# A change to a kernel

A Trainium2 kernel in raw Bass. Each change is traced through the code before it is run; then its result is given, and at the end why.

## The inputs

From the reference program:

~~~python
kernel_name = 'mk_xattn_ffn_d1_seqx_r4_2f1d88'
~~~

The reference program's inputs, by name, type and shape:

~~~text
x: float32 [32, 128, 256]
ctx_1024: float32 [32, 128, 256]
L0_xattn_w_proj: float32 [256, 256]
L0_xattn_b_proj: float32 [256]
L0_ffn_Wr: float32 [8, 256]
L0_ffn_br: float32 [8]
L0_ffn_W1: float32 [8, 1024, 256]
L0_ffn_b1: float32 [8, 1024]
L0_ffn_W2: float32 [8, 256, 1024]
L0_ffn_b2: float32 [8, 256]
~~~

## The kernel

This version passes the check below.

~~~python
from contextlib import ExitStack
import concourse.bass as bass
from concourse import mybir
P = 128
D = 256
H = 16
DH = D // H
PAIRS = H // 2
NB = 32
TOK = NB * P
E = 8
F = 1024
KC = D // P
FC = F // P
TILES = TOK // P + E - 1
REGION = TOK + P
SPARE = E * REGION
ROW = D + 16
NOWHERE = 1.0e6
SCALE = 1.0 / DH ** 0.5
EPS = 1e-5
F32 = mybir.dt.float32
F32R = mybir.dt.float32r
BF16 = mybir.dt.bfloat16
I32 = mybir.dt.int32
U32 = mybir.dt.uint32
ALU = mybir.AluOpType
ACT = mybir.ActivationFunctionType
AX = mybir.AxisListType
CONST_COLS = {}
CONST_WIDTH = 0
for _name, _n in (("ident", P), ("before", P), ("region", E), ("taken_first", E), ("count_back", E), ("pad_row", E), ("expert", E),
                  ("full_rows", TOK // P), ("tile", TILES), ("tile_row", TILES), ("minus_hi", 1), ("lane", 1), ("power", 1), ("round", 1),
                  ("part0", 1), ("part1", 1), ("part2", 1)):
    CONST_COLS[_name] = (CONST_WIDTH, CONST_WIDTH + _n)
    CONST_WIDTH += _n
RING = (("p2", 1), ("p3", 1), ("p0", 0), ("p1", 0), ("q_a", -1), ("q_b", -1), ("n", 3), ("o", 1))
UNROLL = 4
FIRST_A, LAST_A = -5, NB + 4
LOOP_A = (2, 7)
FIRST_F, LAST_F = -3, TILES + 1
LOOP_F = (1, 9)
def uses_before(step):
    return sum(1 for s in range(FIRST_A, step) for _, lag in RING if 0 <= s - lag < NB)
STEADY = uses_before(UNROLL * LOOP_A[0]) - len(RING) * UNROLL * LOOP_A[0]
class Step:
    def __init__(self, round_, place, count):
        self.round, self.place, self.count = round_, place, count
        self.fixed = isinstance(round_, int)
        self.number = UNROLL * round_ + place
    def has(self, lag, least=0):
        return not self.fixed or least <= self.number - lag < self.count
    def item(self, lag):
        return self.number - lag
    def side(self, lag, n=2):
        return (self.place - lag) % n
    def turn(self, lag, n=2):
        return UNROLL // n * self.round + (self.place - lag) // n
    def ring(self, name, back=0):
        at = [n for n, _ in RING].index(name)
        if not self.fixed:
            return self.number * len(RING) + (STEADY - back * len(RING) + at)
        s = self.number - back
        return uses_before(s) + sum(1 for _, lag in RING[:at] if 0 <= s - lag < NB)
    def bank(self, name):
        if self.fixed:
            return self.ring(name) % 2
        return (STEADY + [n for n, _ in RING].index(name)) % 2
def walk(engine, first, last, loop, count, body):
    for s in range(first, UNROLL * loop[0]):
        body(Step(s // UNROLL, s % UNROLL, count))
    with engine.Fori(loop[0], loop[1]) as round_:
        for place in range(UNROLL):
            body(Step(round_, place, count))
    for s in range(UNROLL * loop[1], last + 1):
        body(Step(s // UNROLL, s % UNROLL, count))
def spread(ap, axis, n):
    names = [f"a{i}" for i in range(len(ap.shape))]
    inner = names[:axis] + [f"(o {names[axis]})"] + names[axis + 1:]
    out = names[:axis] + ["o", names[axis]] + names[axis + 1:]
    v = ap.rearrange(" ".join(inner) + " -> " + " ".join(out), o=1)
    shape = list(v.shape)
    shape[axis] = n
    return v.to_broadcast(shape)
def repeat_last(ap, n):
    names = [f"a{i}" for i in range(len(ap.shape))]
    v = ap.rearrange(" ".join(names[:-1] + [f"({names[-1]} o)"]) + " -> " + " ".join(names + ["o"]), o=1)
    return v.to_broadcast(list(ap.shape) + [n])
def build(nc, x, ctx_rows, ctx_heads, w_proj_t, b_proj, wr_t, b_r, experts, b1_cols, b2, consts, out):
    routed = nc.dram_tensor("routed", (SPARE + P, ROW), F32).ap()
    x_rows = x.rearrange("b t d -> (b t) d")
    out_rows = out.rearrange("b t d -> (b t) d")
    with ExitStack() as ctx:
        def sb(name, shape, dt, where=None):
            return (where or ctx).enter_context(nc.sbuf_tensor(name, shape, dt))
        def sem(name):
            return ctx.enter_context(nc.semaphore(name))
        def sems(name):
            return [sem(f"{name}{i}") for i in range(2)]
        psum_s = [ctx.enter_context(nc.psum_tensor(f"scores{h}", [P, PAIRS, P], F32)) for h in range(2)]
        psum_r = [ctx.enter_context(nc.psum_tensor(f"transfer{i}", [P, 512], F32)) for i in range(2)]
        psum_m = [ctx.enter_context(nc.psum_tensor(f"sums{i}", [P, 512], F32)) for i in range(2)]
        cst = sb("cst", [P, CONST_WIDTH], F32)
        def const(name):
            a, b = CONST_COLS[name]
            return cst[:, a:b]
        ident = const("ident")
        before = sb("before", [P, P], BF16)
        ones_bf = sb("ones_bf", [P, P], BF16)
        b_proj_parts = sb("b_proj_parts", [P, D], BF16)
        w_proj_sb = sb("w_proj_sb", [P, KC, D], F32)
        wr_sb = sb("wr_sb", [P, KC, E], F32)
        b1_sb = sb("b1_sb", [P, E, FC], F32)
        w_sb = sb("w_sb", [P, 4 * E, F], F32)
        taken = sb("taken", [P, E], BF16)
        pad = sb("pad", [P, ROW], F32)
        consts_in = sem("consts_in")
        consts_set = sem("consts_set")
        experts_in = sem("experts_in")
        spare_written = sem("spare_written")
        x_in, row_out = ([sem(f"{n}{i}") for i in range(4)] for n in ("x_in", "row_out"))
        k_in, v_in, xr_in = sems("k_in"), sems("v_in"), sems("xr_in")
        stats1, root1, shift1, norm1 = sem("stats1"), sem("root1"), sem("shift1"), sem("norm1")
        q_lo = sem("q_lo")
        k_neg, k_split, k_ready = sem("k_neg"), sem("k_split"), sem("k_ready")
        scores_done = sems("scores_done")
        row_max = sem("row_max")
        shifted_done = sems("shifted_done")
        ring_full, ring_read = sem("ring_full"), sem("ring_read")
        pv_done, pv_read, back_done = sem("pv_done"), sem("pv_read"), sem("back_done")
        recip_done, o_done = sem("recip_done"), sem("o_done")
        proj_done, x2_done = sem("proj_done"), sem("x2_done")
        stats2, root2, shift2, norm2 = sem("stats2"), sem("root2"), sem("shift2"), sem("norm2")
        logits_done, logits_read = sem("logits_done"), sem("logits_read")
        choice, hot_done = sem("choice"), sem("hot_done")
        rank_done, taken_done, place, place_done = sem("rank_done"), sem("taken_done"), sem("place"), sem("place_done")
        number_set = sem("number_set")
        CHAIN = 3
        CONSTS_IN = 16 * 6
        CONSTS_SET = 7
        NUMBERS = 9
        SMALL = 384
        QUAD = 4
        a = ExitStack()
        with a:
            b_proj_sb = sb("b_proj_sb", [P, D], F32, a)
            b_r_sb = sb("b_r_sb", [P, E], F32, a)
            x_sb = [sb(f"x_sb{i}", [P, D], F32, a) for i in range(4)]
            xn = sb("xn", [P, D], F32, a)
            q_parts = [sb(f"q_parts{i}", [P, H, 2, 2, DH], F32, a) for i in range(2)]
            q_t = sb("q_t", [P, PAIRS, P], F32R, a)
            k_raw = [sb(f"k_raw{i}", [P, PAIRS, P], F32, a) for i in range(2)]
            k_parts = [sb(f"k_parts{i}", [P, PAIRS, P], F32R, a) for i in range(2)]
            k_t = sb("k_t", [P, PAIRS, 2, P], F32R, a)
            shifted = [sb(f"shifted{i}", [P, PAIRS, P], F32, a) for i in range(2)]
            p_t = sb("p_t", [P, H, P], F32, a)
            v_one = [sb(f"v_one{i}", [P, H, DH + 1], F32, a) for i in range(2)]
            xr_sb = [sb(f"xr_sb{i}", [P, D], F32, a) for i in range(2)]
            pv_t = sb("pv_t", [P, H // QUAD, P], F32, a)
            o_sb = sb("o_sb", [P, H, DH], F32, a)
            o_t = sb("o_t", [P, KC, P], F32, a)
            row = [sb(f"row{i}", [P, ROW], F32, a) for i in range(4)]
            x2n = sb("x2n", [P, D], F32, a)
            x2n_t = sb("x2n_t", [P, KC, P], F32, a)
            st1, st2 = sb("st1", [P, 6], F32, a), sb("st2", [P, 6], F32, a)
            mv1, mv2 = ([sb(f"mv{n}{i}", [P, 2], F32, a) for i in range(2)] for n in (1, 2))
            ve1, ve2 = ([sb(f"ve{n}{i}", [P, 1], F32, a) for i in range(2)] for n in (1, 2))
            rs1, rs2 = ([sb(f"rs{n}{i}", [P, 1], F32, a) for i in range(2)] for n in (1, 2))
            nm1, nm2 = ([sb(f"nm{n}{i}", [P, 1], F32, a) for i in range(2)] for n in (1, 2))
            smax = sb("smax", [P, H], F32, a)
            recip = sb("recip", [P, H], F32, a)
            logits = sb("logits", [P, E], F32, a)
            top = sb("top", [P, E], F32, a)
            top_at = sb("top_at", [P, E], U32, a)
            top_f = sb("top_f", [P, 1], F32, a)
            hot = [sb(f"hot{i}", [P, E], BF16, a) for i in range(2)]
            spot_x = sb("spot_x", [P, E], F32, a)
            spot_f = sb("spot_f", [P, 1], F32, a)
            spot_i = [sb(f"spot_i{i}", [P, 1], U32, a) for i in range(4)]
            block = a.enter_context(nc.Block())
            @block.sync
            def _(sp):
                sp.dma_start(cst[:, :], consts).then_inc(consts_in, 16)
                def step(s):
                    if s.has(-1, 1):
                        sp.wait_ge(scores_done[1], s.item(-1))
                    elif s.has(-1):
                        sp.wait_ge(consts_set, CONSTS_SET)
                    elif s.has(0):
                        sp.wait_ge(pv_done, s.item(0) - 1)
                    if s.has(0):
                        p = s.side(0)
                        sp.dma_start(v_one[p][:, :, :].rearrange("p h e -> p (h e)"), ctx_rows[bass.ds(s.item(0) * P, P), :]).then_inc(v_in[p], 16)
                    if s.has(-1):
                        p = s.side(-1)
                        sp.wait_ge(k_split, s.item(-1) + 1)
                        for h in range(2):
                            sp.dma_start(k_t[64 * h:64 * h + 64, :, h, :].bitcast(F32), k_parts[p][64 * h:64 * h + 64, :, :].bitcast(F32)).then_inc(k_ready, 16)
                    if s.has(-5):
                        p = s.side(-5, 4)
                        if s.has(-5, 4):
                            sp.wait_ge(norm1, s.item(-5) - 3)
                        sp.dma_start(x_sb[p][:, :], x_rows[bass.ds(s.item(-5) * P, P), :]).then_inc(x_in[p], 16)
                    if s.has(1):
                        p = s.side(1)
                        if s.has(1, 2):
                            sp.wait_ge(x2_done, s.item(1) - 1)
                        sp.dma_start(xr_sb[p][:, :], x_rows[bass.ds(s.item(1) * P, P), :]).then_inc(xr_in[p], 16)
                    if s.has(-4):
                        p = s.side(-4)
                        if s.has(-4, 2):
                            sp.wait_ge(k_split, s.item(-4) - 1)
                        for h in range(2):
                            sp.dma_start(k_raw[p][64 * h:64 * h + 64, :, :],
                                         spread(ctx_heads[bass.ds(s.item(-4), 1), h].rearrange("b d j s -> (b d) (j s)"), 0, 4)
                                         ).then_inc(k_in[p], 16)
                    if s.has(0):
                        sp.dma_start(w_sb[:, bass.ds(s.item(0), 1), :].rearrange("p c f -> p (c f)"),
                                     experts[bass.ds(s.item(0), 1)].rearrange("c p f -> (c p) f")).then_inc(experts_in, 16)
                walk(sp, FIRST_A, LAST_A, (LOOP_A[0], LOOP_A[1] - 1), NB, step)
            @block.gpsimd
            def _(pool):
                pool.memset(pad[:, :], 0.0).then_inc(number_set, 1)
                for p in range(4):
                    pool.memset(row[p][:, D:ROW], 0.0).then_inc(number_set, 1)
                pool.wait_ge(consts_in, CONSTS_IN)
                pool.wait_ge(number_set, 5)
                pool.memset(pad[:, D:D + 1], NOWHERE).then_inc(consts_set, 1)
                for p in range(4):
                    pool.tensor_scalar(row[p][:, D:D + 1], const("lane"), float((p - UNROLL) * P), None, ALU.add).then_inc(number_set, 1)
                def step(s):
                    if s.has(3):
                        p = s.side(3)
                        pool.wait_ge(stats2, CHAIN * (s.item(3) + 1))
                        if s.has(3, 2):
                            pool.wait_ge(norm2, s.item(3) - 1)
                        pool.tensor_tensor(rs2[p][:, :], ve2[p][:, :], const("power"), ALU.pow).then_inc(root2, 1)
                    if s.has(-3):
                        q = s.side(-3)
                        pool.wait_ge(stats1, CHAIN * (s.item(-3) + 1))
                        if s.has(-3, 2):
                            pool.wait_ge(norm1, s.item(-3) - 1)
                        pool.tensor_tensor(rs1[q][:, :], ve1[q][:, :], const("power"), ALU.pow).then_inc(root1, 1)
                    if s.has(3):
                        pool.wait_ge(root2, s.item(3) + 1)
                    if s.has(-3):
                        pool.wait_ge(root1, s.item(-3) + 1)
                    if s.has(3):
                        r = s.side(3, 4)
                        if s.has(3, 4):
                            pool.wait_ge(row_out[r], 16 * s.turn(3, 4))
                        else:
                            pool.wait_ge(number_set, 6 + r)
                        pool.tensor_tensor(row[r][:, D:D + 1], row[r][:, D:D + 1], const("round"), ALU.add).then_inc(number_set, 1)
                        pool.tensor_scalar(nm2[p][:, :], mv2[p][:, 0:1], rs2[p][:, 0:1], -1.0, ALU.mult, ALU.mult).then_inc(shift2, 1)
                    if s.has(-3):
                        pool.tensor_scalar(nm1[q][:, :], mv1[q][:, 0:1], rs1[q][:, 0:1], -1.0, ALU.mult, ALU.mult).then_inc(shift1, 1)
                    if s.has(-2):
                        p = s.side(-2)
                        pool.wait_ge(k_neg, s.item(-2) + 1)
                        pool.tensor_tensor(k_parts[p][:, :, :], k_raw[p][:, :, :], k_parts[p][:, :, :].bitcast(F32), ALU.add
                                           ).then_inc(k_split, 1)
                        pool.wait_ge(norm1, s.item(-2) + 1)
                        lo = [q_parts[p][:, :, c, 1, :] for c in range(2)]
                        hi = [q_parts[p][:, :, c, 0, :] for c in range(2)]
                        x_heads = xn[:, :].rearrange("p (h d) -> p h d", h=H)
                        pool.tensor_tensor(lo[0], x_heads, hi[0], ALU.subtract).then_inc(q_lo, 1)
                    if s.has(5):
                        pool.wait_ge(number_set, NUMBERS + s.item(5) + 1)
                        pool.wait_ge(place_done, s.item(5) + 1)
                    if s.has(-2):
                        pool.tensor_tensor(lo[1], x_heads, hi[1], ALU.subtract).then_inc(q_lo, 1)
                    if s.has(5):
                        r = s.side(5, 4)
                        pool.indirect_dma_start(
                            out=routed, out_offset=bass.IndirectOffsetOnAxis(ap=spot_i[r][:, 0:1], axis=0),
                            in_=row[r][:, :], in_offset=None).then_inc(row_out[r], 16)
                walk(pool, FIRST_A, LAST_A, LOOP_A, NB, step)
                for p in range(4):
                    pool.wait_ge(row_out[p], 16 * (NB // 4))
                pool.wait_ge(spare_written, 16)
            @block.scalar
            def _(act):
                act.dma_start(b_proj_sb[:, :], spread(b_proj, 0, P)).then_inc(consts_in, 16)
                act.dma_start(w_proj_sb[:, :, :], w_proj_t.rearrange("(c p) n -> p c n", p=P)).then_inc(consts_in, 16)
                act.dma_start(wr_sb[:, :, :], wr_t.rearrange("(c p) n -> p c n", p=P)).then_inc(consts_in, 16)
                act.dma_start(b_r_sb[:, :], spread(b_r, 0, P)).then_inc(consts_in, 16)
                act.dma_start(b1_sb[:, :, :], b1_cols).then_inc(consts_in, 16)
                act.wait_ge(consts_set, CONSTS_SET)
                act.dma_start(routed[SPARE:SPARE + P, :], pad[:, :]).then_inc(spare_written, 16)
                def read_ring(s, name, out, func, scale=1.0):
                    n = s.ring(name)
                    act.wait_ge(ring_full, n + 1)
                    src = psum_r[s.bank(name)][:, 0:out.free_size()]
                    if len(out.shape) == 3:
                        src = src.rearrange("p (c t) -> p c t", c=out.shape[1])
                    act.activation(out, src, func, scale=scale).then_inc(ring_read, 1)
                def step(s):
                    if s.has(1):
                        for n in range(2, 4):
                            read_ring(s, f"p{n}", p_t[:, 4 * n:4 * n + 4, :], ACT.Exp, scale=SCALE)
                    if s.has(3):
                        p, r = s.side(3), s.side(3, 4)
                        act.wait_ge(shift2, s.item(3) + 1)
                        if s.has(3, 1) and not s.has(1):
                            act.wait_ge(ring_full, s.ring("n", 1) + 1)
                        act.activation(x2n[:, :], row[r][:, 0:D], ACT.Identity, bias=nm2[p][:, 0:1], scale=rs2[p][:, 0:1]).then_inc(norm2, 1)
                    if s.has(-2):
                        p, r = s.side(-2), s.side(-2, 4)
                        act.wait_ge(shift1, s.item(-2) + 1)
                        if s.has(-2, 2) and not s.has(1):
                            act.wait_ge(ring_full, s.ring("q_b", 1) + 1)
                        act.activation(q_parts[p][:, :, :, 0, :].bitcast(F32R),
                                       spread(x_sb[r][:, :].rearrange("p (h d) -> p h d", h=H), 2, 2),
                                       ACT.Identity, bias=nm1[p][:, 0:1], scale=rs1[p][:, 0:1])
                        if s.has(-2, 1) and not s.has(3):
                            act.wait_ge(q_lo, 2 * s.item(-2))
                        act.activation(xn[:, :], x_sb[r][:, :], ACT.Identity, bias=nm1[p][:, 0:1], scale=rs1[p][:, 0:1]).then_inc(norm1, 1)
                    if s.has(1):
                        act.wait_ge(pv_done, s.item(1) + 1)
                        act.activation(pv_t[:, :, :], psum_m[0][:, :].rearrange("p (g t) -> p g t", t=P), ACT.Copy).then_inc(pv_read, 1)
                    if s.has(0):
                        for n in range(2):
                            read_ring(s, f"p{n}", p_t[:, 4 * n:4 * n + 4, :], ACT.Exp, scale=SCALE)
                    if s.has(-1):
                        for n, name in enumerate(("q_a", "q_b")):
                            read_ring(s, name, q_t[:, 4 * n:4 * n + 4, :], ACT.Copy)
                    if s.has(3):
                        read_ring(s, "n", x2n_t[:, :, :], ACT.Copy)
                    if s.has(1):
                        read_ring(s, "o", o_t[:, :, :], ACT.Copy)
                    if s.has(-3):
                        p = s.side(-3)
                        act.wait_ge(k_in[p], 32 * (s.turn(-3) + 1))
                        if s.has(-3, 2) and not s.has(1):
                            act.wait_ge(k_ready, 32 * (s.item(-3) - 1))
                        act.activation(k_parts[p][:, :, :], k_raw[p][:, :, :], ACT.Copy, scale=const("minus_hi")).then_inc(k_neg, 1)
                walk(act, FIRST_A, LAST_A, LOOP_A, NB, step)
            @block.tensor
            def _(pe):
                pe.wait_ge(consts_in, CONSTS_IN)
                pe.wait_ge(consts_set, CONSTS_SET)
                def transposes(s, name, parts):
                    n = s.ring(name)
                    if not s.fixed or n >= 2:
                        pe.wait_ge(ring_read, n - 1)
                    for c, part in enumerate(parts):
                        last = pe.transpose(psum_r[s.bank(name)][:, P * c:P * c + P], part, ident)
                    last.then_inc(ring_full, 1)
                def scores(s, half):
                    if s.has(-1, 1) and half == 1:
                        pe.wait_ge(shifted_done[half], s.item(-1))
                    for j in range(PAIRS // 2):
                        pair = PAIRS // 2 * half + j
                        last = pe.matmul(psum_s[half][:, 2 * j:2 * j + 2, :], q_t[:, pair, :], k_t[:, pair, :, :],
                                         start=True, stop=True)
                    last.then_inc(scores_done[half], 1)
                def step(s):
                    small = psum_m[1][:, SMALL:SMALL + 2 * E]
                    if s.has(1):
                        if not s.has(0):
                            pe.wait_ge(shifted_done[1], s.item(1) + 1)
                        for n in range(2, 4):
                            transposes(s, f"p{n}", [shifted[1][:, 4 * n - 8 + j, :] for j in range(4)])
                    if s.has(2):
                        pe.wait_ge(ring_read, s.ring("o", 1) + 1)
                        pe.matmul(psum_m[1][:, 0:D], ones_bf[:, :], b_proj_parts[:, :], start=True, stop=False)
                        for c in range(KC):
                            last = pe.matmul(psum_m[1][:, 0:D], o_t[:, c, :], w_proj_sb[:, c, :], start=False, stop=(c == KC - 1))
                        last.then_inc(proj_done, 1)
                    if s.has(1):
                        b = s.item(1)
                        pe.wait_ge(ring_read, s.ring("p3") + 1)
                        pe.wait_ge(v_in[s.side(1)], 16 * (s.turn(1) + 1))
                        for h in range(H):
                            j, g = h % QUAD, h // QUAD
                            last = pe.matmul(psum_m[0][32 * j:32 * j + DH + 1, P * g:P * g + P], v_one[s.side(1)][:, h, :], p_t[:, h, :],
                                             start=True, stop=True)
                        last.then_inc(pv_done, 1)
                    if s.has(0):
                        pe.wait_ge(shifted_done[0], s.item(0) + 1)
                        for n in range(2):
                            transposes(s, f"p{n}", [shifted[0][:, 4 * n + j, :] for j in range(4)])
                    if s.has(1):
                        pe.wait_ge(pv_read, s.item(1) + 1)
                        if s.has(4):
                            pe.wait_ge(logits_read, s.item(4) + 1)
                        elif s.has(2):
                            pe.wait_ge(x2_done, s.item(2) + 1)
                        for g in range(H // QUAD):
                            last = pe.transpose(psum_m[1][:, P * g:P * g + P], pv_t[:, g, :], ident)
                        last.then_inc(back_done, 1)
                    if s.has(-1):
                        pe.wait_ge(q_lo, 2 * (s.item(-1) + 1))
                        parts = q_parts[s.side(-1)][:, :, :, :, :].rearrange("p (j h) c s d -> p j (h c s d)", h=2)
                        transposes(s, "q_a", [parts[:, j, :] for j in range(4)])
                        transposes(s, "q_b", [parts[:, j, :] for j in range(4, 8)])
                    if s.has(3):
                        pe.wait_ge(norm2, s.item(3) + 1)
                        transposes(s, "n", [x2n[:, P * c:P * c + P] for c in range(KC)])
                    if s.has(-1):
                        pe.wait_ge(ring_read, s.ring("q_b") + 1)
                        pe.wait_ge(k_ready, 32 * (s.item(-1) + 1))
                        scores(s, 0)
                    if s.has(1):
                        pe.wait_ge(o_done, s.item(1) + 1)
                        flat = o_sb[:, :, :].rearrange("p h d -> p (h d)")
                        transposes(s, "o", [flat[:, P * c:P * c + P] for c in range(KC)])
                    if s.has(4):
                        b = s.item(4)
                        pe.wait_ge(hot_done, b + 1)
                        pe.matmul(small[:, 0:E], before[:, :], hot[s.side(4)][:, :], start=True, stop=False)
                        pe.matmul(small[:, 0:E], ones_bf[:, :], taken[:, :], start=False, stop=True).then_inc(rank_done, 1)
                    if s.has(3):
                        pe.wait_ge(ring_read, s.ring("n") + 1)
                        if s.has(3, 1) and not s.has(1):
                            pe.wait_ge(logits_read, s.item(3))
                        for c in range(KC):
                            last = pe.matmul(small[:, E:2 * E], x2n_t[:, c, :], wr_sb[:, c, :], start=(c == 0), stop=(c == KC - 1))
                        last.then_inc(logits_done, 1)
                    if s.has(-1):
                        scores(s, 1)
                walk(pe, FIRST_A, LAST_A, LOOP_A, NB, step)
            @block.vector
            def _(dve):
                dve.memset(k_t[:, :, :, :].bitcast(F32), 0.0).then_inc(consts_set, 1)
                dve.memset(psum_m[0][:, :], 0.0).then_inc(consts_set, 1)
                dve.memset(ones_bf[:, :], 1.0).then_inc(consts_set, 1)
                dve.wait_ge(consts_in, CONSTS_IN)
                dve.tensor_copy(before[:, :], const("before")).then_inc(consts_set, 1)
                dve.tensor_copy(taken[:, :], const("taken_first")).then_inc(consts_set, 1)
                split, rest, kept = sem("split"), o_sb[:, :, :].rearrange("p h d -> p (h d)"), xr_sb[1][:, :]
                dve.tensor_copy(b_proj_parts[:, :], b_proj_sb[:, :]).then_inc(split, 1)
                dve.wait_ge(split, 1)
                dve.tensor_tensor(rest, b_proj_sb[:, :], b_proj_parts[:, :], ALU.subtract).then_inc(split, 1)
                dve.tensor_scalar(kept, b_proj_parts[:, :], const("part0"), None, ALU.mult).then_inc(split, 1)
                dve.wait_ge(split, 3)
                dve.tensor_copy(b_proj_parts[:, :], rest).then_inc(split, 1)
                dve.wait_ge(split, 4)
                dve.scalar_tensor_tensor(out=kept, in0=b_proj_parts[:, :], scalar=const("part1"), in1=kept,
                                         op0=ALU.mult, op1=ALU.add).then_inc(split, 1)
                dve.tensor_tensor(rest, rest, b_proj_parts[:, :], ALU.subtract).then_inc(split, 1)
                dve.wait_ge(split, 6)
                dve.scalar_tensor_tensor(out=kept, in0=rest, scalar=const("part2"), in1=kept,
                                         op0=ALU.mult, op1=ALU.add).then_inc(split, 1)
                dve.wait_ge(split, 7)
                dve.tensor_copy(b_proj_parts[:, :], kept).then_inc(consts_set, 1)
                dve.wait_ge(consts_set, CONSTS_SET)
                def largest(s, half):
                    b = s.item(0)
                    dve.wait_ge(scores_done[half], b + 1)
                    dve.tensor_reduce(smax[:, 8 * half:8 * half + 8], psum_s[half][:, :, :], AX.X, ALU.max).then_inc(row_max, 1)
                def shift(s, half):
                    b = s.item(0)
                    dve.wait_ge(row_max, 2 * b + half + 1)
                    if s.has(0, 1) and half == 1 and not s.has(2):
                        dve.wait_ge(ring_full, s.ring("p3") + 1)
                    dve.tensor_tensor(shifted[half][:, :, :], psum_s[half][:, :, :],
                                      repeat_last(smax[:, 8 * half:8 * half + 8], P), ALU.subtract).then_inc(shifted_done[half], 1)
                def step(s):
                    small = psum_m[1][:, SMALL:SMALL + 2 * E]
                    n0, n1, n2, n4, n5, nw = (s.has(lag) for lag in (0, 1, 2, 4, 5, -4))
                    b1_, b2_, b4, b5, bw = (s.item(lag) for lag in (1, 2, 4, 5, -4))
                    if n0:
                        largest(s, 0)
                    if nw:
                        dve.wait_ge(x_in[s.side(-4, 4)], 16 * (s.turn(-4, 4) + 1))
                        if s.has(-4, 1) and not s.has(0, 1):
                            dve.wait_ge(stats1, CHAIN * bw)
                        dve.bn_stats(st1[:, :], x_sb[s.side(-4, 4)][:, :]).then_inc(stats1, 1)
                    if n0:
                        shift(s, 0)
                    if n2:
                        r2 = s.side(2, 4)
                        dve.wait_ge(proj_done, b2_ + 1)
                        dve.wait_ge(xr_in[s.side(2)], 16 * (s.turn(2) + 1))
                        if s.has(2, 4):
                            dve.wait_ge(row_out[r2], 16 * s.turn(2, 4))
                        dve.tensor_tensor(row[r2][:, 0:D], psum_m[1][:, 0:D], xr_sb[s.side(2)][:, :], ALU.add).then_inc(x2_done, 1)
                    if n4:
                        dve.wait_ge(logits_done, b4 + 1)
                    if n5:
                        h5 = hot[s.side(5)][:, :]
                        dve.wait_ge(rank_done, b5 + 1)
                        if s.has(5, 1) and not n0:
                            dve.wait_ge(place_done, b5)
                        dve.tensor_tensor_reduce(spot_x[:, :], small[:, 0:E], h5, 1.0, 0.0, ALU.mult, ALU.add,
                                                 spot_f[:, :]).then_inc(place, 1)
                    if n4:
                        if s.has(4, 1) and not n0:
                            dve.wait_ge(hot_done, b4)
                        dve.tensor_tensor(logits[:, :], small[:, E:2 * E], b_r_sb[:, :], ALU.add).then_inc(logits_read, 1)
                    if n4:
                        dve.wait_ge(logits_read, b4 + 1)
                    if n2:
                        if not n4:
                            dve.wait_ge(x2_done, b2_ + 1)
                        dve.bn_stats(st2[:, :], row[r2][:, 0:D]).then_inc(stats2, 1)
                    if n5:
                        dve.tensor_tensor(taken[:, :], taken[:, :], h5, ALU.add).then_inc(taken_done, 1)
                    if n4:
                        dve.max(top[:, :], logits[:, :]).then_inc(choice, 1)
                        dve.wait_ge(choice, 3 * b4 + 1)
                    if n5:
                        if not n4:
                            dve.wait_ge(place, b5 + 1)
                        dve.tensor_scalar(spot_i[s.side(5, 4)][:, :], spot_f[:, :], float(E // 2 * REGION), None, ALU.add).then_inc(place_done, 1)
                    if n4:
                        dve.max_index(top_at[:, :], top[:, :], logits[:, :]).then_inc(choice, 1)
                    if nw:
                        if not n4:
                            dve.wait_ge(stats1, CHAIN * bw + 1)
                        if s.has(-4, 2):
                            dve.wait_ge(shift1, bw - 1)
                    if n2:
                        if not n4:
                            dve.wait_ge(stats2, CHAIN * b2_ + 1)
                        if s.has(2, 2) and not nw:
                            dve.wait_ge(shift2, b2_ - 1)
                    if n0:
                        largest(s, 1)
                    if n2:
                        dve.bn_aggr(mv2[s.side(2)][:, :], st2[:, :]).then_inc(stats2, 1)
                    if nw:
                        dve.bn_aggr(mv1[s.side(-4)][:, :], st1[:, :]).then_inc(stats1, 1)
                    if n4:
                        dve.wait_ge(choice, 3 * b4 + 2)
                        dve.tensor_copy(top_f[:, :], top_at[:, 0:1]).then_inc(choice, 1)
                    if n1:
                        sums = psum_m[1][:, :].rearrange("p (h e) -> p h e", h=H)
                        dve.wait_ge(back_done, b1_ + 1)
                        dve.reciprocal(recip[:, :], sums[:, :, DH]).then_inc(recip_done, 1)
                    if n4:
                        dve.wait_ge(choice, 3 * b4 + 3)
                        dve.tensor_scalar(hot[s.side(4)][:, :], const("expert"), top_f[:, 0:1], None, ALU.is_equal).then_inc(hot_done, 1)
                    if n2:
                        if not n4:
                            dve.wait_ge(stats2, CHAIN * b2_ + 2)
                        dve.tensor_scalar(ve2[s.side(2)][:, :], mv2[s.side(2)][:, 1:2], EPS, None, ALU.add).then_inc(stats2, 1)
                    if nw:
                        if not n4:
                            dve.wait_ge(stats1, CHAIN * bw + 2)
                        dve.tensor_scalar(ve1[s.side(-4)][:, :], mv1[s.side(-4)][:, 1:2], EPS, None, ALU.add).then_inc(stats1, 1)
                    if n1:
                        dve.wait_ge(recip_done, b1_ + 1)
                        dve.tensor_tensor(o_sb[:, :, :], sums[:, :, 0:DH], repeat_last(recip[:, :], DH), ALU.mult).then_inc(o_done, 1)
                    if n0:
                        shift(s, 1)
                walk(dve, FIRST_A, LAST_A, LOOP_A, NB, step)
        with ExitStack() as f:
            b2_sb = sb("b2_sb", [P, E, D], F32, f)
            w_now = [sb(f"w_now{i}", [P, KC, F], F32, f) for i in range(2)]
            b1_now = [sb(f"b1_now{i}", [P, FC], F32, f) for i in range(2)]
            t_in = [sb(f"t_in{i}", [P, ROW], F32, f) for i in range(4)]
            t_res = [sb(f"t_res{i}", [P, D + 1], F32, f) for i in range(2)]
            t_id = [sb(f"t_id{i}", [P, 1], U32, f) for i in range(2)]
            t_n = [sb(f"t_n{i}", [P, D], F32, f) for i in range(2)]
            t_nt = [sb(f"t_nt{i}", [P, KC, P], F32, f) for i in range(2)]
            hid = [sb(f"hid{i}", [P, FC, P], F32, f) for i in range(2)]
            t_out = [sb(f"t_out{i}", [P, D], F32, f) for i in range(2)]
            st = sb("st", [P, 6], F32, f)
            mv = sb("mv", [P, 2], F32, f)
            ve = sb("ve", [P, 1], F32, f)
            rs = sb("rs", [P, 1], F32, f)
            count = sb("count", [P, E], F32, f)
            pad_f = sb("pad_f", [P, E], F32, f)
            pad_i = [sb(f"pad_i{e}", [P, 1], U32, f) for e in range(E)]
            over = sb("over", [P, E, TOK // P], F32, f)
            tiles_of = sb("tiles_of", [P, E], F32, f)
            tiles_to = sb("tiles_to", [P, E], F32, f)
            tiles_at = sb("tiles_at", [P, E], F32, f)
            region_less = sb("region_less", [P, E], F32, f)
            past = sb("past", [P, TILES, E], F32, f)
            expert_f = sb("expert_f", [P, TILES], F32, f)
            is_expert = sb("is_expert", [P, TILES, E], F32, f)
            row_part = sb("row_part", [P, TILES, E], F32, f)
            row_f = sb("row_f", [P, TILES], F32, f)
            row_g = sb("row_g", [P, TILES], F32, f)
            row_h = sb("row_h", [P, TILES], F32, f)
            row_k = sb("row_k", [P, TILES], F32, f)
            tile_row = sb("tile_row", [P, TILES], I32, f)
            tile_expert = sb("tile_expert", [P, TILES], I32, f)
            counted, plan, pads_placed, pads_out, tables = (
                sem("counted"), sem("plan"), sem("pads_placed"), sem("pads_out"), sem("tables"))
            b2_in = sem("b2_in")
            t_loaded, t_done = [sem(f"t_loaded{i}") for i in range(4)], sems("t_done")
            t_root = sem("t_root")
            t_ln, t_kept, t_turned, t_turned_read = sem("t_ln"), sem("t_kept"), sem("t_turned"), sem("t_turned_read")
            w1_set, b1_set = sem("w1_set"), sem("b1_set")
            hid_done, hid_read, y_done, y_read = sem("hid_done"), sem("hid_read"), sem("y_done"), sem("y_read")
            block = f.enter_context(nc.Block())
            @block.sync
            def _(sp):
                sp.dma_start(b2_sb[:, :, :].rearrange("p e d -> p (e d)"), spread(b2, 0, P)).then_inc(b2_in, 16)
                sp.wait_ge(pads_out, 16 * E)
                sp.wait_ge(tables, 2)
                def step(s):
                    if s.has(-3):
                        p = s.side(-3, 4)
                        row = sp.value_load(tile_row[0:1, bass.ds(s.item(-3), 1)], min_val=0, max_val=SPARE)
                        if s.has(-3, 4):
                            sp.wait_ge(t_kept, 2 * (s.item(-3) - 3))
                        sp.dma_start(t_in[p][:, :], routed[bass.ds(row, P), :]).then_inc(t_loaded[p], 16)
                walk(sp, FIRST_F, LAST_F, LOOP_F, TILES, step)
            @block.gpsimd
            def _(pool):
                pool.wait_ge(pads_placed, E)
                for e in range(E):
                    pool.indirect_dma_start(
                        out=routed, out_offset=bass.IndirectOffsetOnAxis(ap=pad_i[e][:, 0:1], axis=0),
                        in_=pad[:, :], in_offset=None).then_inc(pads_out, 16)
                def step(s):
                    if s.has(2):
                        pool.wait_ge(y_read, 2 * (s.item(2) + 1))
                    if s.has(-2):
                        pool.wait_ge(t_ln, (CHAIN + 1) * s.item(-2) + CHAIN)
                        pool.tensor_tensor(rs[:, :], ve[:, :], const("power"), ALU.pow).then_inc(t_root, 1)
                    if s.has(2):
                        p = s.side(2)
                        pool.indirect_dma_start(
                            out=out_rows, out_offset=bass.IndirectOffsetOnAxis(ap=t_id[p][:, 0:1], axis=0),
                            in_=t_out[p][:, :], in_offset=None, bounds_check=TOK - 1, oob_is_err=False).then_inc(t_done[p], 16)
                walk(pool, FIRST_F, LAST_F, LOOP_F, TILES, step)
                for p in range(2):
                    pool.wait_ge(t_done[p], 16 * ((TILES + 1 - p) // 2))
            @block.scalar
            def _(act):
                def step(s):
                    if s.has(-1):
                        p = s.side(-1)
                        act.wait_ge(t_turned, s.item(-1) + 1)
                        if s.has(-1, 2):
                            act.wait_ge(hid_done, 2 * (s.item(-1) - 1))
                        act.activation(t_nt[p][:, :, :], psum_r[p][:, 0:D].rearrange("p (c t) -> p c t", c=KC), ACT.Copy).then_inc(t_turned_read, 1)
                    if s.has(0):
                        p = s.side(0)
                        act.wait_ge(b1_set, s.item(0) + 1)
                        if s.has(0, 2):
                            act.wait_ge(y_done, s.item(0) - 1)
                        for c in range(FC):
                            if c % 4 == 0:
                                act.wait_ge(hid_done, 2 * s.item(0) + c // 4 + 1)
                            act.activation(hid[p][:, c, :], psum_s[p][:, c, :], ACT.Relu, bias=b1_now[p][:, c:c + 1]).then_inc(hid_read, 1)
                walk(act, FIRST_F, LAST_F, LOOP_F, TILES, step)
            @block.tensor
            def _(pe):
                pe.matmul(psum_m[0][:, 0:E], ones_bf[:, :], taken[:, :], start=True, stop=True).then_inc(counted, 1)
                pe.wait_ge(tables, 2)
                pe.wait_ge(experts_in, 16 * NB)
                def step(s):
                    if s.has(-1):
                        b, p = s.item(-1), s.side(-1)
                        pe.wait_ge(t_ln, (CHAIN + 1) * (b + 1))
                        if s.has(-1, 2):
                            pe.wait_ge(t_turned_read, b - 1)
                        for c in range(KC):
                            last = pe.transpose(psum_r[p][:, P * c:P * c + P], t_n[p][:, P * c:P * c + P], ident)
                        last.then_inc(t_turned, 1)
                    if s.has(1):
                        b, p = s.item(1), s.side(1)
                        e = pe.value_load(tile_expert[0:1, bass.ds(b, 1)], min_val=0, max_val=E - 1)
                        if s.has(1, 2):
                            pe.wait_ge(y_read, 2 * (b - 1))
                        else:
                            pe.wait_ge(plan, 1)
                        for c in range(FC):
                            if c % 4 == 0:
                                pe.wait_ge(hid_read, FC * b + c + 4)
                            w2 = w_sb[:, bass.ds(4 * e + 2 + c // 4, 1), D * (c % 4):D * (c % 4 + 1)].rearrange("p a d -> p (a d)")
                            last = pe.matmul(psum_m[p][:, 0:D], hid[p][:, c, :], w2, start=(c == 0), stop=(c == FC - 1))
                        last.then_inc(y_done, 1)
                    if s.has(0):
                        b, p = s.item(0), s.side(0)
                        pe.wait_ge(t_turned_read, b + 1)
                        pe.wait_ge(w1_set, b + 1)
                        if s.has(0, 2):
                            pe.wait_ge(hid_read, FC * (b - 1))
                        for c in range(FC):
                            for k in range(KC):
                                last = pe.matmul(psum_s[p][:, c, :], w_now[p][:, k, P * c:P * c + P], t_nt[p][:, k, :],
                                                 start=(k == 0), stop=(k == KC - 1))
                            if c % 4 == 3:
                                last.then_inc(hid_done, 1)
                walk(pe, FIRST_F, LAST_F, LOOP_F, TILES, step)
            @block.vector
            def _(dve):
                at = [0]
                def then(ins):
                    ins.then_inc(plan, 1)
                    at[0] += 1
                    dve.wait_ge(plan, at[0])
                dve.wait_ge(counted, 1)
                then(dve.tensor_tensor(count[:, :], psum_m[0][:, 0:E], const("count_back"), ALU.add))
                then(dve.tensor_tensor(pad_f[:, :], count[:, :], const("pad_row"), ALU.add))
                for e in range(E):
                    dve.tensor_copy(pad_i[e][:, :], pad_f[:, e:e + 1]).then_inc(pads_placed, 1)
                then(dve.tensor_tensor(over[:, :, :], repeat_last(count[:, :], TOK // P), spread(const("full_rows"), 1, E), ALU.is_gt))
                then(dve.tensor_reduce(tiles_of[:, :], over[:, :, :], AX.X, ALU.add))
                then(dve.tensor_tensor_scan(tiles_to[:, :], tiles_of[:, :], tiles_of[:, :], 0.0, ALU.add, ALU.bypass))
                then(dve.tensor_tensor(tiles_at[:, :], tiles_to[:, :], tiles_of[:, :], ALU.subtract))
                then(dve.scalar_tensor_tensor(out=region_less[:, :], in0=tiles_at[:, :], scalar=-float(P), in1=const("region"),
                                              op0=ALU.mult, op1=ALU.add))
                then(dve.tensor_tensor(past[:, :, :], spread(tiles_to[:, :], 1, TILES), repeat_last(const("tile"), E), ALU.is_le))
                then(dve.tensor_reduce(expert_f[:, :], past[:, :, :], AX.X, ALU.add))
                then(dve.tensor_tensor(is_expert[:, :, :], repeat_last(expert_f[:, :], E), spread(const("expert"), 1, TILES), ALU.is_equal))
                then(dve.tensor_tensor(row_part[:, :, :], is_expert[:, :, :], spread(region_less[:, :], 1, TILES), ALU.mult))
                then(dve.tensor_reduce(row_f[:, :], row_part[:, :, :], AX.X, ALU.add))
                then(dve.tensor_tensor(row_g[:, :], row_f[:, :], const("tile_row"), ALU.add))
                then(dve.tensor_scalar(row_h[:, :], expert_f[:, :], float(E), float(SPARE), ALU.is_ge, ALU.mult))
                then(dve.tensor_tensor(row_k[:, :], row_g[:, :], row_h[:, :], ALU.add))
                dve.tensor_scalar(tile_row[:, :], row_k[:, :], float(SPARE), None, ALU.min).then_inc(tables, 1)
                dve.tensor_scalar(tile_expert[:, :], expert_f[:, :], float(E - 1), None, ALU.min).then_inc(tables, 1)
                dve.wait_ge(tables, 2)
                dve.wait_ge(experts_in, 16 * NB)
                dve.wait_ge(b2_in, 16)
                def step(s):
                    if s.has(-2):
                        b, p, p4 = s.item(-2), s.side(-2), s.side(-2, 4)
                        base = (CHAIN + 1) * b
                        dve.wait_ge(t_loaded[p4], 16 * (s.turn(-2, 4) + 1))
                        if s.has(-2, 1):
                            dve.wait_ge(t_ln, base)
                        dve.bn_stats(st[:, :], t_in[p4][:, 0:D]).then_inc(t_ln, 1)
                        dve.wait_ge(t_ln, base + 1)
                    if s.has(-1):
                        q = s.side(-1)
                        e = dve.value_load(tile_expert[0:1, bass.ds(s.item(-1), 1)], min_val=0, max_val=E - 1)
                        if s.has(-1, 2):
                            dve.wait_ge(hid_done, 2 * (s.item(-1) - 1))
                        dve.tensor_copy(w_now[q][:, :, :], w_sb[:, bass.ds(4 * e, 2), :]).then_inc(w1_set, 1)
                    if s.has(-2):
                        dve.bn_aggr(mv[:, :], st[:, :]).then_inc(t_ln, 1)
                        dve.wait_ge(t_ln, base + 2)
                        dve.tensor_scalar(ve[:, :], mv[:, 1:2], EPS, None, ALU.add).then_inc(t_ln, 1)
                    if s.has(0):
                        r, r4 = s.side(0), s.side(0, 4)
                        e0 = dve.value_load(tile_expert[0:1, bass.ds(s.item(0), 1)], min_val=0, max_val=E - 1)
                        if s.has(0, 2):
                            dve.wait_ge(y_read, 2 * (s.item(0) - 1))
                        dve.tensor_tensor(t_res[r][:, 0:D], t_in[r4][:, 0:D], b2_sb[:, bass.ds(e0, 1), :].rearrange("p a d -> p (a d)"),
                                          ALU.add).then_inc(t_kept, 1)
                        dve.tensor_copy(t_res[r][:, D:D + 1], t_in[r4][:, D:D + 1]).then_inc(t_kept, 1)
                    if s.has(-2):
                        dve.wait_ge(t_root, b + 1)
                        if s.has(-2, 2):
                            dve.wait_ge(t_turned, b - 1)
                        dve.tensor_scalar(t_n[p][:, :], t_in[p4][:, 0:D], mv[:, 0:1], rs[:, 0:1], ALU.subtract, ALU.mult).then_inc(t_ln, 1)
                    if s.has(1):
                        q = s.side(1)
                        dve.wait_ge(y_done, s.item(1) + 1)
                        if s.has(1, 2):
                            dve.wait_ge(t_done[q], 16 * s.turn(1))
                        dve.wait_ge(t_kept, 2 * (s.item(1) + 1))
                        dve.tensor_tensor(t_out[q][:, :], psum_m[q][:, 0:D], t_res[q][:, 0:D], ALU.add).then_inc(y_read, 1)
                        dve.tensor_copy(t_id[q][:, :], t_res[q][:, D:D + 1]).then_inc(y_read, 1)
                    if s.has(-1):
                        if s.has(-1, 2):
                            dve.wait_ge(hid_read, FC * (s.item(-1) - 1))
                        dve.tensor_copy(b1_now[s.side(-1)][:, :], b1_sb[:, bass.ds(e, 1), :].rearrange("p a c -> p (a c)")).then_inc(b1_set, 1)
                walk(dve, FIRST_F, LAST_F, LOOP_F, TILES, step)
def constants():
    import numpy as np
    t = np.zeros((P, CONST_WIDTH), np.float32)
    def put(name, value):
        a, b = CONST_COLS[name]
        t[:, a:b] = value
    lane = np.arange(P)
    put("ident", np.eye(P))
    put("before", lane[:, None] < lane[None, :])
    put("region", REGION * np.arange(E)[None])
    put("taken_first", REGION // P * (np.arange(E)[None] - E // 2))
    put("count_back", REGION * (E // 2 - np.arange(E)[None]))
    put("pad_row", REGION * np.arange(E)[None] + lane[:, None])
    put("expert", np.arange(E)[None])
    put("full_rows", P * np.arange(TOK // P)[None])
    put("tile", np.arange(TILES)[None])
    put("tile_row", P * np.arange(TILES)[None])
    put("minus_hi", -(lane // 32 % 2)[:, None])
    put("lane", lane[:, None])
    put("power", -0.5)
    put("round", UNROLL * P)
    for part in range(3):
        put(f"part{part}", (lane == part)[:, None])
    return t
def kernel(x, ctx_1024, L0_xattn_w_proj, L0_xattn_b_proj, L0_ffn_Wr, L0_ffn_br, L0_ffn_W1, L0_ffn_b1, L0_ffn_W2, L0_ffn_b2):
    import numpy as np
    import concourse.bacc as bacc
    from concourse.bass_utils import run_bass_kernel_spmd
    x = np.asarray(x)
    ctx = np.asarray(ctx_1024)
    heads = ctx.reshape(NB, P, PAIRS, 2, DH).transpose(0, 3, 4, 2, 1)
    w1 = np.asarray(L0_ffn_W1).transpose(0, 2, 1).reshape(E, 2, P, F)
    w2 = np.asarray(L0_ffn_W2).transpose(0, 2, 1).reshape(E, 2, FC // 2, P, D).transpose(0, 1, 3, 2, 4).reshape(E, 2, P, F)
    arrays = {
        "x": x,
        "ctx_rows": np.concatenate([ctx.reshape(TOK, H, DH), np.ones((TOK, H, 1), ctx.dtype)], axis=2).reshape(TOK, H * (DH + 1)),
        "ctx_heads": heads,
        "w_proj_t": np.asarray(L0_xattn_w_proj).T,
        "b_proj": np.asarray(L0_xattn_b_proj).reshape(1, D),
        "wr_t": np.asarray(L0_ffn_Wr).T,
        "b_r": np.asarray(L0_ffn_br).reshape(1, E),
        "experts": np.concatenate([w1, w2], axis=1).reshape(4 * E, P, F),
        "b1_cols": np.asarray(L0_ffn_b1).reshape(E, FC, P).transpose(2, 0, 1),
        "b2": np.asarray(L0_ffn_b2).reshape(1, E * D),
        "consts": constants(),
    }
    arrays = {f"in_{k}": np.ascontiguousarray(v) for k, v in arrays.items()}
    nc = bacc.Bacc("TRN2", target_bir_lowering=False, num_devices=1)
    args = [nc.dram_tensor(k, v.shape, mybir.dt.from_np(v.dtype), kind="ExternalInput").ap() for k, v in arrays.items()]
    out = nc.dram_tensor("out", (NB, P, D), F32, kind="ExternalOutput").ap()
    build(nc, *args, out)
    r = run_bass_kernel_spmd(nc, [arrays], core_ids=[0])
    return r.results[0]["out"]
~~~

## The check

Each version is built for the chip and then run in the instruction-level simulator with its race detector on. The run must end, and the outputs must be finite and agree with the reference within bounds. A version can fail by a data race, a semaphore race, a deadlock, NaN or inf, wrong values, a read of memory that it has not written, or a refusal by the build. The simulator fills memory that was never written with NaN and refuses most reads of bytes that still belong to an earlier tile. The race detector takes semaphore waits and drains, with what follows from them, as order. Queue order serves between TensorE's matmuls and transposes, except in the row-tile case below; on another engine it does not order a compute instruction's write after an earlier compute instruction's read, whatever the distance. It also counts as data races, when nothing orders them, two engines on one PSUM bank and 32-partition quadrant, reads included; two matmuls from different row tiles of one tiling mode into one bank and quadrant; and two Pool instructions in which different Q7 cores both read or both write the same 16 partitions, the cores being counted from each operand's start partition. A wait on an engine's compute instruction covers its earlier compute instructions. Most reads of SBUF or PSUM bytes last written under another tensor's name are refused, padding included.

## Change 1, to the kernel above

~~~diff
--- before.py
+++ after.py
@@ -313,28 +313,29 @@
                         act.activation(q_parts[p][:, :, :, 0, :].bitcast(F32R),
                                        spread(x_sb[r][:, :].rearrange("p (h d) -> p h d", h=H), 2, 2),
                                        ACT.Identity, bias=nm1[p][:, 0:1], scale=rs1[p][:, 0:1])
-                        if s.has(-2, 1) and not s.has(3):
-                            act.wait_ge(q_lo, 2 * s.item(-2))
-                        act.activation(xn[:, :], x_sb[r][:, :], ACT.Identity, bias=nm1[p][:, 0:1], scale=rs1[p][:, 0:1]).then_inc(norm1, 1)
                     if s.has(1):
                         act.wait_ge(pv_done, s.item(1) + 1)
                         act.activation(pv_t[:, :, :], psum_m[0][:, :].rearrange("p (g t) -> p g t", t=P), ACT.Copy).then_inc(pv_read, 1)
                     if s.has(0):
                         for n in range(2):
                             read_ring(s, f"p{n}", p_t[:, 4 * n:4 * n + 4, :], ACT.Exp, scale=SCALE)
+                    if s.has(-2):
+                        if s.has(-2, 1) and not s.has(3):
+                            act.wait_ge(q_lo, 2 * s.item(-2))
+                        act.activation(xn[:, :], x_sb[r][:, :], ACT.Identity, bias=nm1[p][:, 0:1], scale=rs1[p][:, 0:1]).then_inc(norm1, 1)
                     if s.has(-1):
                         for n, name in enumerate(("q_a", "q_b")):
                             read_ring(s, name, q_t[:, 4 * n:4 * n + 4, :], ACT.Copy)
                     if s.has(3):
                         read_ring(s, "n", x2n_t[:, :, :], ACT.Copy)
-                    if s.has(1):
-                        read_ring(s, "o", o_t[:, :, :], ACT.Copy)
                     if s.has(-3):
                         p = s.side(-3)
                         act.wait_ge(k_in[p], 32 * (s.turn(-3) + 1))
                         if s.has(-3, 2) and not s.has(1):
                             act.wait_ge(k_ready, 32 * (s.item(-3) - 1))
                         act.activation(k_parts[p][:, :, :], k_raw[p][:, :, :], ACT.Copy, scale=const("minus_hi")).then_inc(k_neg, 1)
+                    if s.has(1):
+                        read_ring(s, "o", o_t[:, :, :], ACT.Copy)
                 walk(act, FIRST_A, LAST_A, LOOP_A, NB, step)
             @block.tensor
             def _(pe):
~~~

### Trace

1. The diff, ScalarE attention block only.
- Hunk a: the `q_lo` wait and the `xn` activation (reads `x_sb[r]`, `nm1`, `rs1`; increments `norm1`) move below the `pv_t` copy and the p0/p1 ring reads.
- Hunk b: `read_ring(s, "o", ...)` (reads `psum_r`, writes `o_t`, waits `ring_full`, increments `ring_read`) moves below the `k_parts` activation (waits `k_in`, `k_ready`; increments `k_neg`).

2. Names in the moved `xn` block. `p, r` are last set in the `s.has(-2)` block above. Between them, `s.has(1)` and `s.has(0)` assign only `n`, and `read_ring` has its own scope. `p` and `r` keep their values.

3. `xn` write against Pool's reads of the item before. Step 1: item 3, `has(3)` false, wait `q_lo >= 6` comes along with the move. Steady steps: the p2 read of step s waits `ring_full` on transposes TensorE issues after `pe.wait_ge(q_lo, 2 * (s.item(-1) + 1))` in step s-1, which is `q_lo >= 2(s+1)` or more: item s+1 is covered. A later position keeps this.

4. Does the later `norm1` close a cycle? `xn` in step s needs `pv_done` and `ring_full` for p0/p1. TensorE reaches these with `shifted_done`, `proj_done`-side waits, `ring_read` p3 and `v_in` item s-1, issued by SP in step s-1. SP's wait `norm1 >= item(-5) - 3` in step s is s+2, raised by ScalarE in step s-1. VectorE's `shift(s, 0)` needs scores from step s-1 and `x_in` from an earlier SP step. Pool waits `norm1 >= s+3` after `root2`, `shift2`, `shift1`, so ScalarE's step s is not starved; `q_lo` from it is needed by TensorE in step s+1. The `row_out` scatter is delayed, and its waiters come three steps later. No cycle.

5. `nm1`/`rs1` reuse: Pool waits `norm1 >= item(-3) - 1` before rewriting; `norm1` still rides on `xn`, which follows the `q_parts` activation on the same engine. Covered.

6. Ring order: reads stay p2, p3, p0, p1, q_a, q_b, n, o, so `ring_read` counts are unchanged. The "o" read gains the waits before `k_parts`: `k_in` item s+3 was issued by SP in step s-1. No hang.

7. The `k_parts[p]` write for item s+3 overwrites item s+1's slot (same side). Readers of item s+1: SP in step s,
`sp.dma_start(k_t[...], k_parts[p][...]).then_inc(k_ready, 16)`, two DMAs, bringing `k_ready` to 32(s+2). ScalarE's own wait `k_ready >= 32 * (s.item(-3) - 1)` is 32(s+2), but only under `s.has(-3, 2) and not s.has(1)`, that is steps -1 and 0. From step 1 to step 28 (`has(-3)` ends at item 31) it is skipped.

8. What ordered it in the passing code? TensorE order in step s: q_a, q_b, "n" transposes, then `pe.wait_ge(k_ready, 32 * (s.item(-1) + 1))` = 32(s+2), `scores(s, 0)`, then "o" transposes raising `ring_full`. ScalarE's "o" read waited on that, so `k_parts` came after the DMAs' completion. Now the write precedes the "o" wait.

9. What remains before the write in step s? The latest waits are `ring_full` for q_b (steps 1, 2) or "n" (steps 3 on). Both are issued by TensorE before its `k_ready` wait of step s; TensorE has then seen only `k_ready >= 32(s+1)` from step s-1. Step 1: write item 4 into `k_parts[0]`; item 2's DMAs from SP step 1 read `k_parts[0]` and bring `k_ready` to 96; ScalarE knows 64.

10. Other routes? `k_in[p]` item s+3 is a DMA issued in SP step s-1, before the item s+1 `k_t` DMAs exist. `norm2` and `shift2` come from Pool's step s head, after `stats2` from VectorE step s-1, which rests on TensorE's step s-1 or earlier. `pv_done` rests on `v_in` item s-1 from SP step s-1. `shifted_done[0]` rests on scores of step s-1. None carries `k_ready` 32(s+2). The Trainium skill, DMA: Bandwidth & Descriptors, states that the completion semaphore is the ordering available for a DMA. The write and the DMA read are unordered on every step from 1 to 28.

11. Remaining accesses. `k_raw` reuse: SP waits `k_split`, unchanged. Pool's add waits `k_neg`, raised earlier now, and also writes `k_parts` in step s+1. `o_t` write: still after its `ring_full` wait, and TensorE's projection waits `ring_read >= ring("o", 1) + 1`. `k_ready` increments are unchanged, so no new semaphore ambiguity.

12. Forecast. No hang and no build change; one lost ordering, ScalarE's write of `k_parts[0]` in step 1 against SP's two DMA reads of it, with no wait between them on any schedule. The race detector is expected to report a data race there.

Verdict before the run: it fails with a data race (chance of passing: 4 in 100).

### Result

The version failed with a data race.

~~~text
RaceCondition: Single-core race (core 0)
WRITE(k_parts0) without proper synchronization with prior op READ(k_parts0) that updates k_ready to 80, but this WRITE only waited on k_ready >= 64. The prior op is SDMA packets on HWDGE queue of SP (qSPDynamicHW) engines 0,1,2,3,4,5,6,7,8,9,10,11,12,13,14,15 (#24 on engine 0).
Prior Instruction I-87 :  SP DMACopy wait:S[k_split]>=3 out=[dt.float32@k_t_set:[[2048, 64], [256, 8], [1, 128]]] in=[dt.float32@k_parts0_set:[[1024, 64], [128, 8], [1, 128]]] queue=qSPDynamicHW mode=Copy oob_is_err=True cce_op=AluOpType.bypass single_packet=False ant_dge_precooked=False  update:S[k_ready]+=16
Current Instruction I-957 : ACT Activation wait:S[k_in0]>=96 out=[dt.float32r@k_parts0_set:[[1024, 128], [1, 1024]]] in=[dt.float32@k_raw0_set:[[1024, 128], [1, 1024]], 0, dt.float32@cst_set+406:[[413, 128], [1, 1]], 0] func=ActivationFunctionType.Copy  update:S[k_neg]++1
~~~

## Trying a fix

Steps 7 to 9 found this: `k_ready` 80 is 64 plus the first DMA of item 2 in step 1; the write, item 4 into `k_parts0`, knows only 64. Its own wait for 96 is skipped by `not s.has(1)`, which the old "o" read justified.

~~~diff
--- before.py
+++ after.py
@@ -332,5 +332,5 @@
                         p = s.side(-3)
                         act.wait_ge(k_in[p], 32 * (s.turn(-3) + 1))
-                        if s.has(-3, 2) and not s.has(1):
+                        if s.has(-3, 2):
                             act.wait_ge(k_ready, 32 * (s.item(-3) - 1))
                         act.activation(k_parts[p][:, :, :], k_raw[p][:, :, :], ACT.Copy, scale=const("minus_hi")).then_inc(k_neg, 1)
~~~

Every reuse of `k_parts` now waits for both DMAs of item s+1. No cycle: SP issues them after scores of step s-1 and an earlier `k_split`, before its `norm1` wait. The next `k_ready` increments follow `scores_done[1]`, hence TensorE's wait for the same count, so no semaphore race. The moved `xn` write stays behind `q_lo`. The remaining risk is a hidden ordering lost by either move. Chance of passing: 92 in 100.

The patched version passed the check.

The run confirms the repair: with `and not s.has(1)` gone the version passes, though it was not run on a chip. It cures the fault, since each reuse of `k_parts` from step -1 on waits for both DMA reads. Both moves are kept; given up is only the unsafe overlap of that write with the DMAs. The printed code shows no other place to mend: the similar `q_b` guard keeps its earlier ring reads.

## Why change 1 failed

The rule: an engine's write over bytes that a DMA reads must be ordered after that DMA's reads, as by a wait on its completion semaphore, the engine's own or one that it inherits from another engine. The message applies it, and the Trainium skill, DMA: Bandwidth & Descriptors, states that this semaphore is the ordering a kernel author has for a DMA. Before the change the "o" read's `ring_full` wait carried TensorE's `k_ready` wait. On a chip (not run) item s+3's values could reach `k_t` in place of item s+1's keys if the DMA lags.

The trace in hindsight. The forecast was right, and steps 8 and 9 decided it. Three remarks were false. In step 3: `q_lo >= 2(s+1)` covers item s only, and item s+1 needs 2(s+2); from step 3 on, the `xn` write is ordered by ScalarE's `shift2` wait, which Pool raises in step s after its two `q_lo` subtractions of step s-1. In step 10: `norm2` is raised by ScalarE, not by Pool. In step 4: "its waiters come three steps later". Item i is scattered in Pool's step i+5; VectorE's `row_out[r2]` wait for item i+4 comes in step i+6, one step later, and Pool's own in step i+7, two steps later. The no-cycle finding stands: the patched version keeps the moved `xn` block and passes the check.

To carry over. When a cross-engine wait is moved later in an engine's step, check every instruction that it now follows and that has no wait of its own for that order, or whose own wait is skipped by a guard such as `not s.has(1)`, and recount which semaphore value that instruction still inherits.
